# A change to a kernel

A Trainium2 kernel in Tile for eight cores. Each change is traced through the code before it is run; then its result is given, and at the end why.

## The inputs

From the reference program:

~~~python
kernel_name = 'mk_hybrid_d1_jaxref_r8_67a14b'
~~~

The reference program's inputs, by name, type and shape, before any split over the cores:

~~~text
L0_attn_a_x: bfloat16 [2, 2048, 128]
L0_attn_a_norm_w: bfloat16 [128]
L0_attn_a_in_proj_w: bfloat16 [772, 128]
L0_attn_a_conv_w: bfloat16 [256, 4]
L0_attn_a_conv_b: bfloat16 [256]
L0_attn_a_A_log: bfloat16 [4]
L0_attn_a_D: bfloat16 [4]
L0_attn_a_dt_bias: bfloat16 [4]
L0_attn_a_out_proj_w: bfloat16 [128, 256]
L0_attn_b_Wq: bfloat16 [128, 128]
L0_attn_b_Wk: bfloat16 [128, 128]
L0_attn_b_Wv: bfloat16 [128, 128]
L0_attn_b_Wo: bfloat16 [128, 128]
L0_ffn_norm_g: bfloat16 [128]
L0_ffn_norm_b: bfloat16 [128]
L0_ffn_slot_g: bfloat16 [128]
L0_ffn_slot_b: bfloat16 [128]
L0_ffn_scale: bfloat16 [1]
L0_ffn_slot_embeds: bfloat16 [16, 64, 128]
L0_ffn_Wg: bfloat16 [16, 128, 256]
L0_ffn_bg: bfloat16 [16, 256]
L0_ffn_Wu: bfloat16 [16, 128, 256]
L0_ffn_bu: bfloat16 [16, 256]
L0_ffn_Wd: bfloat16 [16, 256, 128]
L0_ffn_bd: bfloat16 [16, 128]
~~~

## The kernel

This version passes the check below. Parts that the changes do not touch are left out, as marked.

~~~python
import numpy as np
import ml_dtypes
from concourse import masks, mybir
import concourse.bass as bass
A = mybir.ActivationFunctionType
O = mybir.AluOpType
AX = mybir.AxisListType
BF = mybir.dt.bfloat16
F32 = mybir.dt.float32
ALL8 = [list(range(8))]
EXPSET = "natural_log_exp_and_others"
NEGBIG = -30000.0
def input_shard_spec():
    e8 = ("core_a", "core_b", "hbm")
    return {
        "L0_attn_a_x": ("core_a", ("core_b", "hbm"), None),
        "L0_ffn_slot_embeds": (e8, None, None),
        "L0_ffn_Wg": (e8, None, None),
        "L0_ffn_bg": (e8, None),
        "L0_ffn_Wu": (e8, None, None),
        "L0_ffn_bu": (e8, None),
        "L0_ffn_Wd": (e8, None, None),
        "L0_ffn_bd": (e8, None),
    }
# ... lines 25 to 35 left out
    off, parts, at = {}, [], 0
# ... lines 37 to 42 left out
def _sels():
    sel = np.zeros((4, 640))
    for i in range(4):
        sel[i, i * 128:(i + 1) * 128] = 1
    sel[0, 512:576] = 1
    sel[1, 576:640] = 1
    return sel.astype(ml_dtypes.bfloat16)
def _table():
    t = np.zeros((8, 36), np.float32)
    for p in range(8):
        q, b = p % 4, p // 4
        if q:
            t[p, p - 1] = 1
        for j in range(4):
            for i in range(4):
                t[p, 8 + j * 4 + i] = 1.0 if j < i < q else 0.0
            t[p, 24 + j] = 0.0 if j < q else NEGBIG
            t[p, 28 + 4 * b + j] = 1.0 if j < q else 0.0
    return t
def kernel(tc, ins, outs):
    nc = tc.nc
    V, S, G, P = nc.vector, nc.scalar, nc.gpsimd, nc.tensor
    out = outs[0]
    I = lambda n: ins["L0_" + n]
# ... lines 67 to 75 left out
    ):
# ... lines 77 to 79 left out
        def T(shape, dt=BF, name=None):
            cnt[0] += 1
            return sb.tile(shape, dt, name=name or f"t{cnt[0]}")
        def PS1(shape, dt=F32):
            cnt[0] += 1
            return pp.tile(shape, dt, name=f"p{cnt[0]}", tag="b1", bufs=nb1[0])
        def PS2(shape, dt=F32):
            cnt[0] += 1
            return pp.tile(shape, dt, name=f"p{cnt[0]}", tag="b2", bufs=2)
        def PSA():
            cnt[0] += 1
            return pp.tile([128, 512], F32, name=f"p{cnt[0]}", tag="acc", bufs=2)
        def PSL(shape, dt=F32):
            cnt[0] += 1
            return pp.tile(shape, dt, name=f"p{cnt[0]}", tag="L", bufs=4)
        mm = lambda o, l, r, s=True, e=True: P.matmul(o, lhsT=l, rhs=r, start=s, stop=e)
        def gather(dst, src, pattern="R p f -> S p R f", a2a=False):
            with tc.collective(replica_groups=ALL8, shared_outs=[dst], sems=1) as cc:
                kw = {"rearrange": pattern} if a2a else {"repeat": pattern}
                inc = cc.remote_dma_broadcast_einops(dst, src, remote_sem=cc.sems[0], **kw)
                cc.wait_inc(cc.sems[0], inc, acquire=[dst])
# ... lines 101 to 104 left out
        cst = T([128, cdata.shape[1]], BF, "cst")
# ... lines 106 to 108 left out
        def col(dst, src, q=nc.sync):
            q.dma_start(out=dst, in_=src)
# ... lines 111 to 118 left out
        cb = T([128, 4], F32, "cb")
        E1, E2 = 1e-5, 1e-6
# ... lines 121 to 124 left out
        ident = idt[:]
        tbl = T([128, 36], F32, "tbl")
        G.dma_start(out=tbl[:], in_=tdram[bass.ds(pid, 1), :].broadcast_to([128, 36]))
# ... lines 128 to 130 left out
        G.dma_start(out=se[:], in_=I("ffn_slot_embeds")[:, :, :].rearrange("e s d -> (e s) d"))
# ... lines 132 to 139 left out
        sels = T([4, 640], BF, "sels")
# ... lines 141 to 143 left out
        wd = T([128, 2, 2, 128], BF, "wd")
# ... lines 145 to 150 left out
        bdr = T([2, 128], BF, "bdr")
# ... lines 152 to 155 left out
        K = {n: cst[:, a:a + w] for n, (a, w) in coff.items()}
        def stats_j(st, mv, xt, j):
            V.bn_stats(st[:, j, :], xt[:, j, :])
            V.bn_aggr(mv[:, j, :], st[:, j, :])
        def stats(xt):
            st = T([128, 4, 6], F32)
            mv = T([128, 4, 2], F32)
            for j in range(4):
                stats_j(st, mv, xt, j)
            return mv
        def rsq(var, n, mult, bias):
            ln = T([128, n], F32)
            r = T([128, n], F32)
            S.activation(ln[:], var, A.Ln, bias=bias, scale=mult)
            S.activation(r[:], ln[:], A.Exp, scale=-0.5)
            return r
        def normed(xt, mv, r):
            xh = T([128, 4, 129], BF)
            G.memset(xh[:, :, 128:129], 1.0)
            nmr = T([128, 4], F32)
            V.scalar_tensor_tensor(nmr[:], mv[:, :, 0], -1.0, r[:], op0=O.mult, op1=O.mult)
            for j in (0, 2):
                V.tensor_scalar(xh[:, j, 0:128], xt[:, j, :], mv[:, j, 0:1], r[:, j:j + 1], op0=O.subtract, op1=O.mult)
            for j in (1, 3):
                S.activation(xh[:, j, 0:128], xt[:, j, :], A.Identity, bias=nmr[:, j:j + 1], scale=r[:, j:j + 1])
            return xh
        def transposed(xh):
            pt = PS1([128, 4, 128], BF)
            for j in range(4):
                P.transpose(pt[:, j, :], xh[:, j, 0:128], ident)
            return pt
        with tc.psum_pool(name="ps1", bufs=1) as pp:
            mv0 = stats(x0)
            r2 = rsq(mv0[:, :, 1], 4, 1.0 + E2, cb[:, 1:2])
            xn = normed(x0, mv0, r2)
            pt = transposed(xn)
            xnT = T([128, 515], BF, "xnT")
            xnt = xnT[:, 3:515]
            hsend = T([128, 4], BF, "hsend")
            V.tensor_copy(hsend[:], pt[:, :, 127])
            V.tensor_copy(xnt.rearrange("p (a b) -> p b a", b=4), pt[:])
            hrec = T([128, 8, 4], BF, "hrec")
            gather(hrec[:], hsend[:])
# ... lines 199 to 201 left out
            nw = nwb[:]
            pd = PS1([128, 4], BF)
            P.transpose(pd[:], wdt[:], ident[0:4, 0:4])
            wdtT = T([128, 4], BF, "wdtT")
            V.tensor_scalar(wdtT[:], pd[:], nw, None, op0=O.mult)
            pw = PS1([128, 512], BF)
            for i, c in enumerate([0, 1, 4, 5]):
                P.transpose(pw[:, 128 * i:128 * i + 128], win[:, c, :], ident)
            wT = T([128, 4, 128], BF, "wT")
            V.tensor_scalar(wT[:].rearrange("p a b -> p (a b)"), pw[:], nw, None, op0=O.mult)
# ... lines 212 to 216 left out
            for c in range(2):
                for k in range(4):
                    V.tensor_scalar(dg[:, c, k, :], ident, cwf[:, c, k:k + 1], None, op0=O.mult)
                    mm(px[:, c, k, :], win[:, 2 + c, :], dg[:, c, k, :])
            for c in range(2):
                S.activation(wx[:, c], px[:, c], A.Copy, scale=nw)
            nA = T([128, 4], F32, "nA")
            S.activation(nA[:], alog[:, 0, :], A.Exp)
            pdt = PS1([128, 4, 4])
            for j in range(4):
                mm(pdt[:, j, :], xnt[:, 128 * j:128 * j + 128], wdtT[:])
            u = T([128, 4, 4], F32)
            V.tensor_tensor(u[:], pdt[:], alog[:, 1, :].unsqueeze(1).broadcast_to([128, 4, 4]), op=O.add)
            ua = T([128, 4, 4], F32)
            S.activation(ua[:], u[:], A.Abs)
            S.activation(ua[:], ua[:], A.Exp, scale=-1.0)
            S.activation(ua[:], ua[:], A.Ln, bias=1.0)
            dt = T([128, 4, 4], F32, "dt")
            V.scalar_tensor_tensor(dt[:], u[:], 0.0, ua[:], op0=O.max, op1=O.add)
            a = T([128, 4, 4], BF, "a")
            V.scalar_tensor_tensor(a[:], dt[:], -1.0, nA[:].unsqueeze(1).broadcast_to([128, 4, 4]), op0=O.mult, op1=O.mult)
            pbt = PS1([128, 4, 128])
            for j in range(4):
                mm(pbt[:, j, :], xnt[:, 128 * j:128 * j + 128], wT[:, 2, :])
            Btok = T([128, 4, 128], BF, "Btok")
            S.copy(Btok[:], pbt[:])
            pb = PS1([128, 512])
            mm(pb[:], wT[:, 2, :], xnt)
            BT = T([128, 512], BF, "BT")
            S.copy(BT[:], pb[:])
            pc = PS1([128, 512])
            mm(pc[:], wT[:, 3, :], xnt)
            CT = T([128, 512], BF, "CT")
            V.tensor_copy(CT[:], pc[:])
            ones = K["tri"][:, 128:256]
            tri = K["tri"][:, 0:128]
            pW = PS1([128, 4, 4, 4])
            mm(pW[:], K["suf"], a[:].unsqueeze(2).broadcast_to([128, 4, 4, 4]), True, False)
            for m in range(1, 4):
                mm(pW[:, 0:m, m:4, :], ones, a[:, m, :].unsqueeze(1).unsqueeze(1).broadcast_to([128, m, 4 - m, 4]), False, m == 3)
            W = T([128, 4, 4, 4], F32, "W")
            S.activation(W[:], pW[:], A.Exp)
            WD = T([128, 4, 4], F32, "WD")
            V.tensor_tensor(WD[:], W[:, :, 3, :], dt[:], op=O.mult)
            pT = PS1([128, 4])
            for j in range(4):
                mm(pT[:], ones, a[:, j, :], j == 0, j == 3)
# ... lines 264 to 266 left out
            hm2 = T([128, 3], F32)
            V.tensor_reduce(hm2[:], hm1[:], axis=AX.X, op=O.add)
            V.tensor_copy(xnT[:, 0:3], hm2[:])
            cvf = T([128, 4], F32, "cvf")
            V.tensor_copy(cvf[:, 0:2], convb[:])
            for hh in range(2):
                V.tensor_copy(cvf[64 * hh:64 * hh + 64, 2:4], alog[64 * hh:64 * hh + 64, 2, hh::2])
            xcT = T([128, 2, 512], BF, "xcT")
            zs = T([128, 2, 512], BF, "zs")
# ... lines 276 to 279 left out
            for c in range(2):
                for i, k in enumerate([3, 2, 1, 0]):
                    mm(pxc[:, c, :], wx[:, c, k, :], xnT[:, k:k + 512], i == 0, i == 3)
                S.activation(xcT[:, c, :], pxc[:, c, :], A.Silu, bias=cvf[:, c:c + 1])
            S.activation(zs[:], pz[:], A.Silu)
            S.preload_act_table_set(EXPSET)
            pxt = PS1([128, 4, 2, 128], BF)
            for c in range(2):
                for j in range(4):
                    P.transpose(pxt[:, j, c, :], xcT[:, c, 128 * j:128 * j + 128], ident)
            pxv = pxt[:].rearrange("p j c (g d) -> p (j c g) d", g=2)
            dxe = T([128, 4, 4, 64], BF, "dxe")
            V.tensor_tensor(dxe[:].rearrange("p j h d -> p (j h) d"), pxv,
                            WD[:].rearrange("p j h -> p (j h)").unsqueeze(2).broadcast_to([128, 16, 64]), op=O.mult)
            pS = PS1([128, 256])
            for j in range(4):
                mm(pS[:], Btok[:, j, :], dxe[:, j].rearrange("p h d -> p (h d)"), j == 0, j == 3)
# ... lines 297 to 309 left out
            for j in range(1, 4):
                G.tensor_tensor(dxl[j - 1][:], dtx[:, 0:j], W[:, 0:j, j - 1, :].unsqueeze(3).broadcast_to([128, j, 4, 64]), op=O.mult)
            pG = PS1([128, 4, 128])
            for j in range(4):
                mm(pG[:, j, :], BT[:, 128 * j:128 * j + 128], CT[:, 128 * j:128 * j + 128])
            Gs = T([128, 4, 128], BF, "Gs")
            V.tensor_copy(Gs[:], pG[:])
            M = T([128, 4, 4, 128], BF, "M")
            py = PS2([128, 2, 512])
            for j in range(4):
                pL = PS1([128, 4, 128])
                mm(pL[:], K["ntri"], a[:, j, :].unsqueeze(2).broadcast_to([128, 4, 128]), True, False)
                mm(pL[:], ident, K["neg"].unsqueeze(1).broadcast_to([128, 4, 128]), False, False)
                for h in range(4):
                    mm(pL[:, h, :], a[:, j, h:h + 1].broadcast_to([128, 128]), tri, False, h == 3)
                Ej = T([128, 4, 128], BF)
                S.activation(Ej[:], pL[:], A.Exp)
# ... lines 327 to 338 left out
            Hl = T([128, 3, 256], BF, "Hl")
            S.copy(Hl[:], pH[:, 0:3, :])
            for j in range(4):
                for h in range(4):
# ... lines 343 to 351 left out
            for c in range(2):
                V.scalar_tensor_tensor(ya[:, c, :], xcT[:, c, :], cvf[:, 2 + c:3 + c], py[:, c, :], op0=O.mult, op1=O.add)
            V.tensor_tensor(ya[:], ya[:], zs[:], op=O.mult)
            pyl = PS2([128, 2, 512])
# ... lines 356 to 360 left out
            V.memset(yb[:, :, 0:128], 0.0)
            po = PS1([128, 2, 128], BF)
            for c in range(2):
                P.transpose(po[:, c, :], wout[:, 128 * c:128 * c + 128], ident)
            woT = T([128, 2, 128], BF, "woT")
            S.copy(woT[:], po[:])
            r1 = rsq(mv0[:, :, 1], 4, 1.0, cb[:, 0:1])
            rp = T([128, 4], F32)
            nm = T([128, 4], F32)
            V.tensor_scalar(rp[:], r1[:], 1.0, None, op0=O.add)
            V.scalar_tensor_tensor(nm[:], mv0[:, :, 0], -1.0, r1[:], op0=O.mult, op1=O.mult)
            xres = T([128, 4, 128], F32, "xres")
            for j in range(4):
                G.tensor_scalar(xres[:, j, :], x0[:, j, :], rp[:, j:j + 1], nm[:, j:j + 1], op0=O.mult, op1=O.add)
            V.tensor_copy(vf[:, 1:6], vec[:, 1:6])
            st = T([128, 6], F32)
            smv = T([128, 2], F32)
            V.bn_stats(st[:], se[:])
            V.bn_aggr(smv[:], st[:])
            sr = rsq(smv[:, 1:2], 1, 1.0, cb[:, 0:1])
            seh = T([128, 128], BF)
            V.tensor_scalar(seh[:], se[:], smv[:, 0:1], sr[:], op0=O.subtract, op1=O.mult)
            pse = PS1([128, 128], BF)
            P.transpose(pse[:], seh[:], ident)
            sgb = T([128, 2], F32)
            V.scalar_tensor_tensor(sgb[:], vf[:, 3:5], -1.0, vf[:, 5:6].broadcast_to([128, 2]), op0=O.mult, op1=O.mult)
            seT1 = T([128, 128], BF, "seT1")
            V.tensor_scalar(seT1[:], pse[:], sgb[:, 0:1], sgb[:, 1:2], op0=O.mult, op1=O.add)
            seT = T([128, 8, 128], BF, "seT")
            gather(seT[:], seT1[:])
# ... lines 391 to 397 left out
            for r_ in range(8):
                G.tensor_scalar(lmask[:, r_, :], ident, tbl[:, 28 + r_:29 + r_], None, op0=O.mult)
            pq = PS1([128, 4, 128], BF)
            for i in range(4):
                P.transpose(pq[:, i, :], wqkvo[:, i, :], ident)
            laT = T([128, 4, 128], BF, "laT")
            V.tensor_copy(laT[:], pq[:])
            Tl = srec[:, bass.ds(bat * 4, 4), 256:264].bitcast(F32)
            wm = T([128, 3, 4, 4], F32)
            V.tensor_tensor(wm[:], Tl.rearrange("p i h -> p h i").unsqueeze(1).broadcast_to([128, 3, 4, 4]),
                            tbl[:, 8:20].rearrange("p (j i) -> p j i", i=4).unsqueeze(2).broadcast_to([128, 3, 4, 4]), op=O.mult)
            wsum = T([128, 3, 4], F32)
            V.tensor_reduce(wsum[:], wm[:], axis=AX.X, op=O.add)
            V.tensor_tensor(wsum[:], wsum[:], tbl[:, 24:27].unsqueeze(2).broadcast_to([128, 3, 4]), op=O.add)
            wx3 = T([128, 3, 4], F32)
            S.activation(wx3[:], wsum[:], A.Exp)
# ... lines 414 to 417 left out
            hwf = hw[:].rearrange("p j h d -> p j (h d)")
            V.tensor_tensor(hin[:], hwf[:, 0, :], hwf[:, 1, :], op=O.add)
            V.tensor_tensor(hin[:], hin[:], hwf[:, 2, :], op=O.add)
            pyc = PS2([128, 2, 512])
            yc = T([128, 2, 512], BF, "yc")
            pO = [PS1([128, 128]) for _ in range(4)]
            str4 = lambda t_, c, j: t_[:, c, :].rearrange("p (a b) -> p b a", b=4)[:, j, :]
            for j in range(4):
                for i, (s_, c) in enumerate((s_, c) for s_ in (ya, yb) for c in range(2)):
                    mm(pO[j][:], str4(s_, c, j), woT[:, c, :], i == 0, False)
            for c in range(2):
                mm(pyc[:, c, :], hin[:, 128 * c:128 * c + 128], CT[:])
                V.tensor_tensor(yc[:, c, :], pyc[:, c, :], Rc[:, c, :], op=O.mult)
            x1 = T([128, 4, 128], F32, "x1")
            for j in range(4):
                for c in range(2):
                    mm(pO[j][:], str4(yc, c, j), woT[:, c, :], False, c == 1)
            st1 = T([128, 4, 6], F32)
            mv1 = T([128, 4, 2], F32)
            for j in range(4):
                V.tensor_tensor(x1[:, j, :], pO[j][:], xres[:, j, :], op=O.add)
                stats_j(st1, mv1, x1, j)
        ALLE = {mybir.EngineType.DVE, mybir.EngineType.PE}
        tri64 = K["tri64"]
        zrow = kvp[0:1, 0, 0:128]
        nat = lambda ap: ap.rearrange("p (a b) -> p b a", b=4)
        def ln_pairs(xin, mv, emit_x, mult, bias, tag, wide=True):
            xh = T([128, 4, 129], BF, tag + "xh")
            if wide:
                G.memset(xh[:, :, 128:129], 1.0)
            nmr = T([128, 4], F32)
            ln = T([128, 4], F32)
            r = T([128, 4], F32)
            pt = PS1([128, 4, 128], BF)
            for q in range(2):
                s = slice(2 * q, 2 * q + 2)
                emit_x(2 * q)
                emit_x(2 * q + 1)
                S.activation(ln[:, s], mv[:, s, 1], A.Ln, bias=bias, scale=mult)
                S.activation(r[:, s], ln[:, s], A.Exp, scale=-0.5)
            for q in range(2):
                s = slice(2 * q, 2 * q + 2)
                V.scalar_tensor_tensor(nmr[:, s], mv[:, s, 0], -1.0, r[:, s], op0=O.mult, op1=O.mult)
                for j in (2 * q, 2 * q + 1):
                    if j % 2 == 0:
                        V.tensor_scalar(xh[:, j, 0:128], xin[:, j, :], mv[:, j, 0:1], r[:, j:j + 1], op0=O.subtract, op1=O.mult)
                    else:
                        S.activation(xh[:, j, 0:128], xin[:, j, :], A.Identity, bias=nmr[:, j:j + 1], scale=r[:, j:j + 1])
                for j in (2 * q, 2 * q + 1):
                    P.transpose(pt[:, j, :], xh[:, j, 0:128], ident)
            return xh, pt
        def ffn(xin, mv, emit_x, tag, last=False):
            xh, pt = ln_pairs(xin, mv, emit_x, 1.0 + E1, cb[:, 2:3], tag)
            xaT = T([128, 512], BF, tag + "xaT")
            for q in range(2):
                V.tensor_scalar(xaT[:, 256 * q:256 * q + 256], pt[:, 2 * q:2 * q + 2, :].rearrange("p b a -> p (b a)"),
                                vf[:, 1:2], vf[:, 2:3], op0=O.mult, op1=O.add)
            snf = T([128, 8, 66], F32, tag + "snd")
            snd = snf[:].bitcast(BF)
            seF = seT[:].rearrange("p a b -> p (a b)")
            Ls, Pms, pTs, PTs, pDs = {}, {}, {}, {}, {}
            def logit(t):
                Ls[t] = PSL([128, 512])
                mm(Ls[t][:], seT[:, t, :], xaT[:])
            def copyPT(t):
                PTs[t] = sb.tile([128, 4, 128], BF, name=f"PT{tag}{t}", tag="PT", bufs=3)
                if t in (2, 5):
                    S.copy(PTs[t][:], pTs[t][:])
                else:
                    V.tensor_copy(PTs[t][:], pTs[t][:])
            def disp(t):
                q, i = t // 2, t % 2
                if i == 0:
                    pDs[q] = PSA()[:, 0:258].rearrange("p (i f) -> p i f", i=2)
                for j in range(4):
                    mm(pDs[q][:, i, :], PTs[t][:, j, :], xh[:, j, :], j == 0, j == 3)
                if i:
                    e = S.copy if q < 3 else V.tensor_copy
                    e(snd[:, 2 * q:2 * q + 2, 0:128], pDs[q][:, :, 0:128])
                    (S.copy if q == 3 else V.tensor_copy)(snf[:, 2 * q:2 * q + 2, 64:65], pDs[q][:, :, 128:129])
            for t in range(4):
                logit(t)
            for s in range(10):
                if s < 8:
                    V.tensor_reduce(snf[:, s, 65:66], Ls[s][:], axis=AX.X, op=O.min)
                    Pms[s] = sb.tile([128, 512], BF, name=f"Pm{tag}{s}", tag="Pm", bufs=3)
                    S.activation(Pms[s][:], Ls[s][:], A.Exp, bias=snf[:, s, 65:66], scale=-1.0)
                if s >= 2:
                    copyPT(s - 2)
                    disp(s - 2)
                if s < 8:
                    pTs[s] = PS1([128, 4, 128], BF)
                    for j in range(4):
                        P.transpose(pTs[s][:, j, :], Pms[s][:, 128 * j:128 * j + 128], ident)
                if s + 4 < 8:
                    logit(s + 4)
            rf = T([128, 8, 66], F32, tag + "rcv")
            gather(rf[:], snf[:], "R p S f -> S p R f", True)
            rcv = rf[:].bitcast(BF)
            den = T([128, 4], F32)
            ngh = T([128, 4, 2], F32)
            ng = T([128, 4], F32)
            dnh = T([128, 4, 2], F32)
            CTk = T([128, 8, 4, 128], BF, tag + "CTk")
            pL, Cm, pC = {}, {}, {}
            def c_logit(j):
                for i in range(2):
                    pL[j, i] = PSL([128, 512])
                    mm(pL[j, i][:], xaT[:, 128 * j:128 * j + 128], seF[:, 512 * i:512 * i + 512])
            def c_max(j):
                for i in range(2):
                    V.tensor_reduce(ngh[:, j, i:i + 1], pL[j, i][:], axis=AX.X, op=O.min)
                V.tensor_tensor(ng[:, j:j + 1], ngh[:, j, 0:1], ngh[:, j, 1:2], op=O.min)
            def c_exp(j):
                Cm[j] = sb.tile([128, 8, 128], BF, name=f"Cm{tag}{j}", tag="Cm", bufs=2)
                for i in range(2):
                    S.activation(Cm[j][:, 4 * i:4 * i + 4, :].rearrange("p a b -> p (a b)"), pL[j, i][:], A.Exp, bias=ng[:, j:j + 1],
                                 scale=-1.0, accum_out=dnh[:, j, i:i + 1])
            def c_tr(j):
                pC[j] = PS1([128, 8, 128], BF)
                for t in range(8):
                    P.transpose(pC[j][:, t, :], Cm[j][:, t, :], ident)
            def c_out(j, e):
                (V.tensor_copy if e is V else S.copy)(CTk[:, :, j, :], pC[j][:])
            c_logit(0)
            c_logit(1)
            c_max(0)
            c_exp(0)
            c_max(1)
            c_tr(0)
            c_out(0, V)
            nM = T([128, 2], F32)
            nmv = rf[:, :, 65].rearrange("p (b r) -> p b r", b=2)
            V.tensor_reduce(nM[:], nmv, axis=AX.X, op=O.min)
            w = T([128, 2, 4], F32)
            V.tensor_tensor(w[:], nM[:].unsqueeze(2).broadcast_to([128, 2, 4]), nmv, op=O.subtract)
            S.activation(w[:], w[:], A.Exp)
            c_exp(1)
            c_logit(2)
            c_logit(3)
            ws = T([128, 2, 4], F32)
            V.tensor_tensor(ws[:], w[:], rf[:, :, 64].rearrange("p (b r) -> p b r", b=2), op=O.mult)
            dn = T([128, 2], F32)
            V.tensor_reduce(dn[:], ws[:], axis=AX.X, op=O.add)
            V.reciprocal(dn[:], dn[:])
            wn = T([128, 2, 4], F32)
            V.tensor_tensor(wn[:], w[:], dn[:].unsqueeze(2).broadcast_to([128, 2, 4]), op=O.mult)
            rw = T([128, 2, 4, 128], BF, tag + "rw")
            pSl = PS1([128, 2, 128])
            for b in range(2):
                V.tensor_tensor(rw[:, b], rcv[:, 4 * b:4 * b + 4, 0:128], wn[:, b].unsqueeze(2).broadcast_to([128, 4, 128]), op=O.mult)
                for r_ in range(4):
                    mm(pSl[:, b, :], rw[:, b, r_, :], ident, r_ == 0, r_ == 3)
            S.preload_act_table_set("gelu_and_others")
            sT = T([128, 2, 2, 64], BF, tag + "sT")
            pg = PSA()[:].rearrange("p (a b) -> p a b", a=4)
            pu = PSA()[:].rearrange("p (a b) -> p a b", a=4)
            mm(pg, bgu[:, 0, :], sels[0:4, 0:512], True, False)
            mm(pu, bgu[:, 1, :], sels[0:4, 0:512], True, False)
            for b in range(2):
                V.tensor_scalar(sT[:, :, b, :], pSl[:, b, :].rearrange("p (e s) -> p e s", e=2), vf[:, 1:2], vf[:, 2:3], op0=O.mult, op1=O.add)
            for p_, w_ in ((pg, wg), (pu, wu)):
                for e in range(2):
                    for f in range(2):
                        mm(p_[:, 2 * e + f, :], w_[:, e, 128 * f:128 * f + 128], sT[:, e].rearrange("p b s -> p (b s)"), False, e + f == 2)
            c_max(2)
            ga = T([128, 4, 128], BF, tag + "ga")
            hh = T([128, 4, 128], BF, tag + "hh")
            pe = PS1([128, 2, 128])
            mm(pe[:], sels[0:2, 512:640], bdr[:].unsqueeze(1).broadcast_to([2, 2, 128]), True, False)
            for e in range(2):
                sl = slice(2 * e, 2 * e + 2)
                S.activation(ga[:, sl, :], pg[:, sl, :], A.Gelu)
                V.tensor_tensor(hh[:, sl, :], ga[:, sl, :], pu[:, sl, :], op=O.mult)
                for b in range(2):
                    for f in range(2):
                        mm(pe[64 * e:64 * e + 64, b, :], hh[:, 2 * e + f, 64 * b:64 * b + 64], wd[:, e, f, :], False, b + f == 2)
            eo = T([128, 2, 4, 128], BF, tag + "eo")
            V.tensor_copy(eo[:, 0], pe[:, 0, :].unsqueeze(1).broadcast_to([128, 4, 128]))
            S.copy(eo[:, 1], pe[:, 1, :].unsqueeze(1).broadcast_to([128, 4, 128]))
            S.preload_act_table_set(EXPSET)
            ea = T([128, 8, 128], BF, tag + "ea")
            gather(ea[:], eo[:].rearrange("p b r d -> p (b r) d"), "R p S f -> S p R f", True)
            c_max(3)
            c_exp(2)
            c_tr(1)
            c_out(1, V)
            c_tr(2)
            c_exp(3)
            c_out(2, V)
            c_tr(3)
            c_out(3, S)
            V.tensor_tensor(den[:], dnh[:, :, 0], dnh[:, :, 1], op=O.add)
            rden = T([128, 4], F32)
            V.reciprocal(rden[:], den[:])
            xo = T([128, 4, 128], BF if last else F32, tag + "xo")
            st = T([128, 4, 6], F32)
            mvo = T([128, 4, 2], F32)
            pX = {}
            def out_x(j):
                pX[j] = PSL([128, 128])
                for t in range(8):
                    mm(pX[j][:], CTk[:, t, j, :], ea[:, t, :], t == 0, t == 7)
                V.scalar_tensor_tensor(xo[:, j, :], pX[j][:], rden[:, j:j + 1], xin[:, j, :], op0=O.mult, op1=O.add)
                if not last:
                    stats_j(st, mvo, xo, j)
                elif j % 2:
                    emit(xo, j // 2)
            return xo, mvo, out_x
        def emit(xo, q):
            fin = T([128, 8, 256], BF, f"fin{q}")
            gather(fin[:], xo[:, 2 * q:2 * q + 2, :].rearrange("p a b -> p (a b)"))
            ov = out.rearrange("b t d -> (b t d)").rearrange("(r p j d) -> p r (j d)", r=8, p=128, j=4)
            for h, q_ in enumerate((nc.sync, nc.scalar)):
                q_.dma_start(out=ov[:, 4 * h:4 * h + 4, 256 * q:256 * q + 256], in_=fin[:, 4 * h:4 * h + 4, :])
        def linattn(xin, mv, emit_x):
            xh, pt = ln_pairs(xin, mv, emit_x, 1.0, cb[:, 0:1], "la", False)
            xT = T([128, 512], BF, "laxT")
            V.tensor_copy(nat(xT[:])[:, 0:2], pt[:, 0:2])
            V.tensor_copy(nat(xT[:])[:, 2:4], pt[:, 2:4])
            pf, ex, rl, ft = {}, {}, {}, {}
            for i in (1, 0):
                pf[i] = PSL([128, 512])
                mm(pf[i][:], laT[:, i, :], xT[:])
            pv = PS1([128, 4, 128])
            for j in range(4):
                mm(pv[:, j, :], xT[:, 128 * j:128 * j + 128], laT[:, 2, :])
            for i in (1, 0):
                rl[i] = T([128, 512], F32)
# ... lines 647 to 649 left out
                ft[i] = T([128, 512], BF)
            kT, qT = ft[1], ft[0]
            V.tensor_copy(va[:, :, :, 0:8], pv[:].rearrange("p j (h e) -> p j h e", h=16))
            V.scalar_tensor_tensor(kT[:], pf[1][:], 0.0, ex[1][:], op0=O.max, op1=O.add)
            vaf = va[:].rearrange("p j h e -> p j (h e)")
            pk = PS1([128, 512], BF)
            for j in range(4):
                P.transpose(pk[:, 128 * j:128 * j + 128], kT[:, 128 * j:128 * j + 128], ident)
            ktok = T([128, 4, 128], BF, "ktok")
            S.copy(ktok[:].rearrange("p a b -> p (a b)"), pk[:])
            V.scalar_tensor_tensor(qT[:], pf[0][:], 0.0, ex[0][:], op0=O.max, op1=O.add)
            bm = K["bmask"]
            pKV = PS1([128, 144])
            for j in range(4):
                mm(pKV[:], ktok[:, j, :], vaf[:, j, :], j == 0, j == 3)
            qe = T([128, 4, 512], BF, "qe")
            for hh in range(3):
                V.tensor_scalar(qe[:, hh, :], qT[:], hmf[:, hh:hh + 1], None, op0=O.mult)
            S.activation(qe[:, 3, :], qT[:], A.Copy, scale=hmf[:, 3:4])
            kvs = T([128, 144], BF, "kvs")
            V.tensor_tensor(kvs[:], pKV[:], bm, op=O.mult)
            kvr = T([128, 8, 144], BF, "kvr")
            gather(kvr[:], kvs[:])
            pN = [PSA() for _ in range(2)]
            no = lambda j: pN[j // 2][:, 144 * (j % 2):144 * (j % 2) + 144]
            At = [T([128, 4, 2, 4, 64], BF, f"At{j}") for j in range(2)]
            for i in range(2):
                mm(pN[i][:, 0:288], zrow, cst[0:1, 0:288], True, False)
            tri8 = tri64.unsqueeze(1).broadcast_to([128, 8, 64])
            def intra_a(q):
                for g in range(4):
                    pA = PSL([128, 2, 4, 64])
                    for b_ in range(2):
                        for c in range(2):
                            lo = 128 * (2 * q + b_) + 64 * c
                            mm(pA[64 * c:64 * c + 64, b_], kT[32 * g:32 * g + 32, lo:lo + 64], qe[32 * g:32 * g + 32, :, lo:lo + 64])
                    pa = pA[:].rearrange("p b h t -> p (b h) t")
                    ag = At[q][:, g].rearrange("p b h t -> p (b h) t")
                    if g % 2 == 0:
                        V.tensor_tensor(ag, pa, tri8, op=O.mult)
                    else:
                        S.copy(ag, pa)
                        G.tensor_tensor(ag, ag, tri8, op=O.mult)
            def intra_b(j):
                for h in range(16):
                    for c in range(2):
                        s = slice(64 * c, 64 * c + 64)
                        mm(no(j)[s, 9 * h:9 * h + 9], At[j // 2][s, h // 4, j % 2, h % 4, :], va[s, j, h, :], False, False)
            def inter(j):
                if j:
                    mm(no(j), qT[:, 128 * j:128 * j + 128], kvp[:, j, :], False, False)
                mm(no(j)[64:128, :], qT[:, 128 * j + 64:128 * j + 128], kvh[:, j, :], False, False)
            intra_a(0)
            pP = PS1([128, 3, 144])
            for j in range(1, 4):
                for jj in range(j):
# ... lines 706 to 708 left out
            for i in range(2):
                pHs.append(PS1([128, 2, 144]))
                for b in range(2):
                    mm(pHs[i][:, b, :], ktok[0:64, 2 * i + b, :], vaf[0:64, 2 * i + b, :])
# ... lines 713 to 719 left out
            for j in range(4):
                inter(j)
            pB = PS1([128, 144])
            for r_ in range(8):
                mm(pB[:], lmask[:, r_, :], kvr[:, r_, :], r_ == 0, r_ == 7)
            kvb = T([128, 144], BF, "kvb")
            V.tensor_copy(kvb[:], pB[:])
            for j in range(4):
                if j == 2:
                    intra_b(2)
                    intra_b(3)
                mm(no(j), qT[:, 128 * j:128 * j + 128], kvb[:], False, j % 2 == 1)
            rd = T([128, 4, 16], F32)
            ot = T([128, 4, 128], BF, "ot")
            oT = T([128, 512], BF, "oT")
            for a_ in range(2):
                nv = pN[a_][:, 0:288].rearrange("p (b h e) -> p b h e", b=2, h=16)
                sl = slice(2 * a_, 2 * a_ + 2)
                V.tensor_scalar(rd[:, sl, :], nv[:, :, :, 8], 1e-8, None, op0=O.add)
                V.reciprocal(rd[:, sl, :], rd[:, sl, :])
                pt2 = PS1([128, 256], BF)
                for b_ in range(2):
                    j = 2 * a_ + b_
                    V.tensor_tensor(ot[:, j, :].rearrange("p (h e) -> p h e", h=16), nv[:, b_, :, 0:8],
                                    rd[:, j, :].unsqueeze(2).broadcast_to([128, 16, 8]), op=O.mult)
                    P.transpose(pt2[:, 128 * b_:128 * b_ + 128], ot[:, j, :], ident)
                S.copy(oT[:, 256 * a_:256 * a_ + 256], pt2[:])
            x3 = T([128, 4, 128], F32, "x3")
            st = T([128, 4, 6], F32)
            mvo = T([128, 4, 2], F32)
            def out_x(j):
                pY = PSL([128, 128])
                mm(pY[:], nat(oT[:])[:, j, :], laT[:, 3, :])
                V.tensor_tensor(x3[:, j, :], pY[:], xin[:, j, :], op=O.add)
                stats_j(st, mvo, x3, j)
            return x3, mvo, out_x
        nb1[0] = 2
        with (
            tc.psum_pool(name="ps2", bufs=1) as pp,
            tc.manual_schedule(engines=ALLE),
        ):
            y = ffn(x1, mv1, lambda j: None, "f1")
            y = linattn(*y)
            _, _, fo = ffn(*y, "f2", last=True)
            for j in range(4):
                fo(j)
~~~

## The check

Each version is built for the chip and then run in the instruction-level simulator with its race detector on. The run must end, and the outputs must be finite and agree with the reference within bounds. A version can fail by a data race, a semaphore race, a deadlock, NaN or inf, wrong values, a read of memory that it has not written, or a refusal by the build. The simulator fills memory that was never written with NaN and refuses most reads of bytes that still belong to an earlier tile. Tile gives a tile its slot at its first write; tiles of one tag take their slots in the order in which the code first writes them, while other ready work may be reordered; a deadlock over slots is found when the kernel is built.

## Change 1, to the kernel above

~~~diff
--- before.py
+++ after.py
@@ -440,8 +440,12 @@
         ALLE = {mybir.EngineType.DVE, mybir.EngineType.PE}
         tri64 = K["tri64"]
         zrow = kvp[0:1, 0, 0:128]
+        def warm(n):
+            for _ in range(n):
+                p = PSL([128, 512])
+                mm(p[:], ident, cst[:, 0:512])
         nat = lambda ap: ap.rearrange("p (a b) -> p b a", b=4)
-        def ln_pairs(xin, mv, emit_x, mult, bias, tag, wide=True):
+        def ln_pairs(xin, mv, emit_x, mult, bias, tag, nwarm, wide=True):
             xh = T([128, 4, 129], BF, tag + "xh")
             if wide:
                 G.memset(xh[:, :, 128:129], 1.0)
@@ -451,10 +455,10 @@
             pt = PS1([128, 4, 128], BF)
             for q in range(2):
                 s = slice(2 * q, 2 * q + 2)
-                emit_x(2 * q)
-                emit_x(2 * q + 1)
+                emit_x(q)
                 S.activation(ln[:, s], mv[:, s, 1], A.Ln, bias=bias, scale=mult)
                 S.activation(r[:, s], ln[:, s], A.Exp, scale=-0.5)
+            warm(nwarm)
             for q in range(2):
                 s = slice(2 * q, 2 * q + 2)
                 V.scalar_tensor_tensor(nmr[:, s], mv[:, s, 0], -1.0, r[:, s], op0=O.mult, op1=O.mult)
@@ -466,8 +470,13 @@
                 for j in (2 * q, 2 * q + 1):
                     P.transpose(pt[:, j, :], xh[:, j, 0:128], ident)
             return xh, pt
+        def stats_pair(st, mv, xt, q):
+            for j in (2 * q, 2 * q + 1):
+                V.bn_stats(st[:, j, :], xt[:, j, :])
+            for j in (2 * q, 2 * q + 1):
+                V.bn_aggr(mv[:, j, :], st[:, j, :])
         def ffn(xin, mv, emit_x, tag, last=False):
-            xh, pt = ln_pairs(xin, mv, emit_x, 1.0 + E1, cb[:, 2:3], tag)
+            xh, pt = ln_pairs(xin, mv, emit_x, 1.0 + E1, cb[:, 2:3], tag, 6)
             xaT = T([128, 512], BF, tag + "xaT")
             for q in range(2):
                 V.tensor_scalar(xaT[:, 256 * q:256 * q + 256], pt[:, 2 * q:2 * q + 2, :].rearrange("p b a -> p (b a)"),
@@ -491,10 +500,10 @@
                     pDs[q] = PSA()[:, 0:258].rearrange("p (i f) -> p i f", i=2)
                 for j in range(4):
                     mm(pDs[q][:, i, :], PTs[t][:, j, :], xh[:, j, :], j == 0, j == 3)
-                if i:
-                    e = S.copy if q < 3 else V.tensor_copy
-                    e(snd[:, 2 * q:2 * q + 2, 0:128], pDs[q][:, :, 0:128])
-                    (S.copy if q == 3 else V.tensor_copy)(snf[:, 2 * q:2 * q + 2, 64:65], pDs[q][:, :, 128:129])
+            def evac(q):
+                e = S.copy if q < 3 else V.tensor_copy
+                e(snd[:, 2 * q:2 * q + 2, 0:128], pDs[q][:, :, 0:128])
+                e(snf[:, 2 * q:2 * q + 2, 64:65], pDs[q][:, :, 128:129])
             for t in range(4):
                 logit(t)
             for s in range(10):
@@ -502,6 +511,8 @@
                     V.tensor_reduce(snf[:, s, 65:66], Ls[s][:], axis=AX.X, op=O.min)
                     Pms[s] = sb.tile([128, 512], BF, name=f"Pm{tag}{s}", tag="Pm", bufs=3)
                     S.activation(Pms[s][:], Ls[s][:], A.Exp, bias=snf[:, s, 65:66], scale=-1.0)
+                if s >= 4 and s % 2 == 0:
+                    evac(s // 2 - 2)
                 if s >= 2:
                     copyPT(s - 2)
                     disp(s - 2)
@@ -511,6 +522,7 @@
                         P.transpose(pTs[s][:, j, :], Pms[s][:, 128 * j:128 * j + 128], ident)
                 if s + 4 < 8:
                     logit(s + 4)
+            evac(3)
             rf = T([128, 8, 66], F32, tag + "rcv")
             gather(rf[:], snf[:], "R p S f -> S p R f", True)
             rcv = rf[:].bitcast(BF)
@@ -543,18 +555,21 @@
             c_logit(1)
             c_max(0)
             c_exp(0)
+            c_logit(2)
             c_max(1)
+            c_exp(1)
             c_tr(0)
-            c_out(0, V)
+            c_max(2)
+            c_logit(3)
+            c_tr(1)
+            warm(0)
             nM = T([128, 2], F32)
             nmv = rf[:, :, 65].rearrange("p (b r) -> p b r", b=2)
             V.tensor_reduce(nM[:], nmv, axis=AX.X, op=O.min)
             w = T([128, 2, 4], F32)
             V.tensor_tensor(w[:], nM[:].unsqueeze(2).broadcast_to([128, 2, 4]), nmv, op=O.subtract)
             S.activation(w[:], w[:], A.Exp)
-            c_exp(1)
-            c_logit(2)
-            c_logit(3)
+            c_exp(2)
             ws = T([128, 2, 4], F32)
             V.tensor_tensor(ws[:], w[:], rf[:, :, 64].rearrange("p (b r) -> p b r", b=2), op=O.mult)
             dn = T([128, 2], F32)
@@ -580,49 +595,53 @@
                 for e in range(2):
                     for f in range(2):
                         mm(p_[:, 2 * e + f, :], w_[:, e, 128 * f:128 * f + 128], sT[:, e].rearrange("p b s -> p (b s)"), False, e + f == 2)
-            c_max(2)
+            c_out(0, V)
             ga = T([128, 4, 128], BF, tag + "ga")
             hh = T([128, 4, 128], BF, tag + "hh")
-            pe = PS1([128, 2, 128])
-            mm(pe[:], sels[0:2, 512:640], bdr[:].unsqueeze(1).broadcast_to([2, 2, 128]), True, False)
+            pe = [PSL([128, 128]) for _ in range(2)]
+            for b in range(2):
+                mm(pe[b][:], sels[0:2, 512:640], bdr[:], True, False)
             for e in range(2):
                 sl = slice(2 * e, 2 * e + 2)
                 S.activation(ga[:, sl, :], pg[:, sl, :], A.Gelu)
                 V.tensor_tensor(hh[:, sl, :], ga[:, sl, :], pu[:, sl, :], op=O.mult)
                 for b in range(2):
                     for f in range(2):
-                        mm(pe[64 * e:64 * e + 64, b, :], hh[:, 2 * e + f, 64 * b:64 * b + 64], wd[:, e, f, :], False, b + f == 2)
+                        mm(pe[b][64 * e:64 * e + 64, :], hh[:, 2 * e + f, 64 * b:64 * b + 64], wd[:, e, f, :], False, f == 1)
             eo = T([128, 2, 4, 128], BF, tag + "eo")
-            V.tensor_copy(eo[:, 0], pe[:, 0, :].unsqueeze(1).broadcast_to([128, 4, 128]))
-            S.copy(eo[:, 1], pe[:, 1, :].unsqueeze(1).broadcast_to([128, 4, 128]))
+            V.tensor_copy(eo[:, 0], pe[0][:].unsqueeze(1).broadcast_to([128, 4, 128]))
+            S.copy(eo[:, 1], pe[1][:].unsqueeze(1).broadcast_to([128, 4, 128]))
             S.preload_act_table_set(EXPSET)
             ea = T([128, 8, 128], BF, tag + "ea")
             gather(ea[:], eo[:].rearrange("p b r d -> p (b r) d"), "R p S f -> S p R f", True)
             c_max(3)
-            c_exp(2)
-            c_tr(1)
+            c_exp(3)
             c_out(1, V)
             c_tr(2)
-            c_exp(3)
             c_out(2, V)
+            rden = T([128, 4], F32)
+            def c_den(s):
+                V.tensor_tensor(den[:, s], dnh[:, s, 0], dnh[:, s, 1], op=O.add)
+                V.reciprocal(rden[:, s], den[:, s])
+            c_den(slice(0, 3))
             c_tr(3)
             c_out(3, S)
-            V.tensor_tensor(den[:], dnh[:, :, 0], dnh[:, :, 1], op=O.add)
-            rden = T([128, 4], F32)
-            V.reciprocal(rden[:], den[:])
             xo = T([128, 4, 128], BF if last else F32, tag + "xo")
             st = T([128, 4, 6], F32)
             mvo = T([128, 4, 2], F32)
             pX = {}
-            def out_x(j):
-                pX[j] = PSL([128, 128])
-                for t in range(8):
-                    mm(pX[j][:], CTk[:, t, j, :], ea[:, t, :], t == 0, t == 7)
-                V.scalar_tensor_tensor(xo[:, j, :], pX[j][:], rden[:, j:j + 1], xin[:, j, :], op0=O.mult, op1=O.add)
-                if not last:
-                    stats_j(st, mvo, xo, j)
-                elif j % 2:
-                    emit(xo, j // 2)
+            def out_x(q):
+                if q:
+                    c_den(slice(3, 4))
+                for j in (2 * q, 2 * q + 1):
+                    pX[j] = PSL([128, 128])
+                    for t in range(8):
+                        mm(pX[j][:], CTk[:, t, j, :], ea[:, t, :], t == 0, t == 7)
+                    V.scalar_tensor_tensor(xo[:, j, :], pX[j][:], rden[:, j:j + 1], xin[:, j, :], op0=O.mult, op1=O.add)
+                if last:
+                    emit(xo, q)
+                else:
+                    stats_pair(st, mvo, xo, q)
             return xo, mvo, out_x
         def emit(xo, q):
             fin = T([128, 8, 256], BF, f"fin{q}")
@@ -631,7 +650,7 @@
             for h, q_ in enumerate((nc.sync, nc.scalar)):
                 q_.dma_start(out=ov[:, 4 * h:4 * h + 4, 256 * q:256 * q + 256], in_=fin[:, 4 * h:4 * h + 4, :])
         def linattn(xin, mv, emit_x):
-            xh, pt = ln_pairs(xin, mv, emit_x, 1.0, cb[:, 0:1], "la", False)
+            xh, pt = ln_pairs(xin, mv, emit_x, 1.0, cb[:, 0:1], "la", 5, False)
             xT = T([128, 512], BF, "laxT")
             V.tensor_copy(nat(xT[:])[:, 0:2], pt[:, 0:2])
             V.tensor_copy(nat(xT[:])[:, 2:4], pt[:, 2:4])
@@ -677,19 +696,20 @@
                 mm(pN[i][:, 0:288], zrow, cst[0:1, 0:288], True, False)
             tri8 = tri64.unsqueeze(1).broadcast_to([128, 8, 64])
             def intra_a(q):
-                for g in range(4):
-                    pA = PSL([128, 2, 4, 64])
-                    for b_ in range(2):
-                        for c in range(2):
-                            lo = 128 * (2 * q + b_) + 64 * c
-                            mm(pA[64 * c:64 * c + 64, b_], kT[32 * g:32 * g + 32, lo:lo + 64], qe[32 * g:32 * g + 32, :, lo:lo + 64])
-                    pa = pA[:].rearrange("p b h t -> p (b h) t")
-                    ag = At[q][:, g].rearrange("p b h t -> p (b h) t")
-                    if g % 2 == 0:
-                        V.tensor_tensor(ag, pa, tri8, op=O.mult)
-                    else:
-                        S.copy(ag, pa)
-                        G.tensor_tensor(ag, ag, tri8, op=O.mult)
+                pA = [PSL([128, 2, 4, 64]) for _ in range(4)]
+                for b_ in range(2):
+                    for c in range(2):
+                        lo = 128 * (2 * q + b_) + 64 * c
+                        for g in range(4):
+                            mm(pA[g][64 * c:64 * c + 64, b_], kT[32 * g:32 * g + 32, lo:lo + 64], qe[32 * g:32 * g + 32, :, lo:lo + 64])
+                pa = [p_[:].rearrange("p b h t -> p (b h) t") for p_ in pA]
+                ag = [At[q][:, g].rearrange("p b h t -> p (b h) t") for g in range(4)]
+                for g in (1, 2, 3):
+                    S.copy(ag[g], pa[g])
+                G.tensor_tensor(ag[1], ag[1], tri8, op=O.mult)
+                V.tensor_tensor(ag[0], pa[0], tri8, op=O.mult)
+                for g in (2, 3):
+                    V.tensor_tensor(ag[g], ag[g], tri8, op=O.mult)
             def intra_b(j):
                 for h in range(16):
                     for c in range(2):
@@ -747,11 +767,12 @@
             x3 = T([128, 4, 128], F32, "x3")
             st = T([128, 4, 6], F32)
             mvo = T([128, 4, 2], F32)
-            def out_x(j):
-                pY = PSL([128, 128])
-                mm(pY[:], nat(oT[:])[:, j, :], laT[:, 3, :])
-                V.tensor_tensor(x3[:, j, :], pY[:], xin[:, j, :], op=O.add)
-                stats_j(st, mvo, x3, j)
+            def out_x(q):
+                for j in (2 * q, 2 * q + 1):
+                    pY = PSL([128, 128])
+                    mm(pY[:], nat(oT[:])[:, j, :], laT[:, 3, :])
+                    V.tensor_tensor(x3[:, j, :], pY[:], xin[:, j, :], op=O.add)
+                stats_pair(st, mvo, x3, q)
             return x3, mvo, out_x
         nb1[0] = 2
         with (
@@ -761,5 +782,5 @@
             y = ffn(x1, mv1, lambda j: None, "f1")
             y = linattn(*y)
             _, _, fo = ffn(*y, "f2", last=True)
-            for j in range(4):
-                fo(j)
+            for q in range(2):
+                fo(q)
~~~

### Trace

1. Hunks in order.
 - `warm(n)`: n `PSL` tiles (tag "L", 4 slots), each written by one matmul and never read.
 - `ln_pairs`: new `nwarm`; `emit_x(q)` once per pair; `warm(nwarm)` between the loops.
 - `stats_pair`: two `bn_stats`, then two `bn_aggr`.
 - `evac(q)`: the copies out of `pDs[q]` (tag "acc", 2 slots) move to s = 4, 6, 8 and after the loop.
 - Second half of `ffn`: `c_logit`, `c_max`, `c_exp`, `c_tr` are moved earlier; `c_out(0, V)` is moved later (tag "b1", 2 slots; tag "L"; tag "Cm", 2 slots).
 - `pe` becomes two `PSL` tiles, with a bias matmul each.
 - `c_den` splits `den`/`rden`; `out_x` works by pair in `ffn` and `linattn`.
 - `intra_a`: four `pA` tiles at once, the g loop innermost, masks divided between G and V.
 - The last loop calls `fo(q)` for two pairs.

2. `warm`. Operands: `ident` and `cst[:, 0:512]`, both bf16 in SBUF; the output is 512 fp32, one bank, start and stop both set. `_consts` is partly left out, but `K` slices from `cst` include `tri` (256 wide or more), `suf` and `ntri`, used as 128-wide stationaries, and `neg` (128 wide): 640 columns or more. Does an unread tile hold its slot? Its only accessor is its matmul, so its release follows that matmul. Six tiles over four slots pass on PE alone. `warm(0)` emits nothing.

3. Pair statistics. For q = 0, `out_x(0)` writes x columns 0 and 1 and their `mvo`; `S.activation(ln[:, s], mv[:, s, 1] ...)` then reads columns 0:2. For q = 1 it is 2:4. In the first `ffn` the lambda writes nothing, and `mv1` was filled before. The reads are covered.

4. `evac` against tag "acc". `disp(0)` at s=2 and `disp(1)` at s=3 fill `pDs[0]`; `evac(0)` is at s=4, before `disp(2)`. `pDs[1]` fills at s=4, 5 and is copied at s=6; `pDs[2]` fills at s=6, 7 and is copied at s=8; `pDs[3]` fills at s=8, 9 and is copied after the loop. `pDs[2]` takes the slot of `pDs[0]`, released by copies issued at s=4. All of `snf` columns 0:66 are written before `gather(rf[:], snf[:], ...)`. No cycle appears here, and both slots are free again for `pg` and `pu`.

5. Tag "L" in the second half. `c_logit(0)` and `c_logit(1)` take four slots. `c_logit(2)` needs the `pL[0, i]` released: their readers are `c_max(0)` and `c_exp(0)`, both issued earlier. `c_logit(3)` needs `pL[1, i]` released: `c_max(1)` and `c_exp(1)` are earlier. The two `pe` tiles need `pL[2, i]` released: `c_max(2)` and `c_exp(2)` are earlier. Tag "Cm": `Cm[2]` needs `Cm[0]` read by `c_tr(0)`, `Cm[3]` needs `Cm[1]` read by `c_tr(1)`, each earlier. Both tags close.

6. Tag "b1". `nb1[0] = 2` is set before pool "ps2", so `PS1` has two slots. The bank total is b1 2 + acc 2 + L 4 = 8, the whole of PSUM by the Trainium skill's PSUM page, so no spare bank exists. In the new order:
 - `c_tr(0)`: `pC[0]` takes one slot; [128, 8, 128] bf16 is 2 KiB, a bank.
 - `c_tr(1)`: `pC[1]` takes the other slot.
 - `pSl = PS1([128, 2, 128])`, on lines the diff leaves unchanged, is the third tile. Its first write is `mm(pSl[:, b, :], rw[:, b, r_, :], ident, ...)` with b = 0, r_ = 0.
 Which read releases `pC[0]`? Only `c_out(0, V)`, a vector copy into `CTk[:, :, 0, :]`. It used to follow `c_tr(0)` directly; it now stands after the gate and up matmuls. `c_out(1, V)`, the only read of `pC[1]`, comes later still, after the `ea` gather.

7. Can `c_out(0, V)` run ahead of that point? Between `pSl` and it on the vector engine stands `V.tensor_scalar(sT[:, :, b, :], pSl[:, b, :]...)`, which reads `pSl`. The region is `tc.manual_schedule(engines=ALLE)` with `ALLE = {DVE, PE}`, whose plain meaning is that these two engines keep the written order. The Trainium skill describes the vector queue as strict FIFO, so on the machine a copy behind a blocked `tensor_scalar` cannot overtake it. The chain is then:
 - the `pSl` matmul waits for the slot of `pC[0]`;
 - that slot waits for `c_out(0, V)`;
 - `c_out(0, V)` waits behind the `sT` operation on DVE;
 - the `sT` operation waits for the `pSl` matmul.
 This is a cycle. It is met in the first call, `ffn(x1, mv1, ..., "f1")`. An earlier b1 tile gives no help: the `pTs` were all copied out and `pC[0]`, `pC[1]` are the two latest.

8. Check against the old order: `c_tr(0)`, `c_out(0, V)`, then `pSl` and `pe` in b1, and `c_tr(1)` only after the gather. At most two b1 tiles were pending there. The new order has three pending with two slots, so the count disagrees by exactly one. Moving `pe` to "L" does not help, because it comes after `pSl`.

9. The `pe` tiles. The bias matmul starts all 128 partitions of `pe[b]`, columns 0:128; the later writes accumulate into partitions 64e to 64e+63 with stop at f == 1. Two banks, one start each, so no start clears the other's bits. `sels[0:2, 512:640]` and `bdr[:]` both have two partitions. Legal.

10. `c_den(slice(0, 3))` reads `dnh[:, 0:3]`, written by `c_exp(0..2)`; `c_den(slice(3, 4))` in `out_x(1)` reads column 3 after `c_exp(3)`. `rden` columns 0 and 1 are used at q = 0, and 2 and 3 at q = 1. Covered.

11. `intra_a`. Four `pA` tiles fill the four L slots; row tiles g = 0..3 each have their own bank, which satisfies the skill's rule on different row tiles writing one bank. All of `ag[1..3]` is copied by S before masking, and G touches only SBUF. `pA[0]` is read by V. The mask still multiplies every g once. Closed.

12. Ranking: the b1 cycle of steps 6 and 7 comes first and depends on no timing, provided that DVE keeps written order; only `manual_schedule` leaving DVE free to hoist `c_out(0, V)` would avoid it. The other hunks close. The forecast is a slot deadlock, found when the kernel is built.

Verdict before the run: it deadlocks (chance of passing: 8 in 100).

### Result

The version deadlocked.

~~~text
concourse.bass_interp.DeadlockException: Deadlock detected!
Tile p186_840 (needed by I-842, InstMatmult from kernel.py::95) is waiting for a slot of tag 'b1' of pool 'ps2' (bufs=2); all of that tag's slots are held by p176_799, p179_815.
If the tiles on a line above must be live at the same time, raise bufs= for their tag or give some of them another tag.
Core 0, ins I-843, InstMatmult from kernel.py::95 deadlocked waiting for instruction I-842, InstMatmult from kernel.py::95 to start in instruction I-843
Core 0, ins I-844, InstMatmult from kernel.py::95 deadlocked waiting for instruction I-843, InstMatmult from kernel.py::95 to start in instruction I-844
~~~

## Trying a fix

Steps 6 and 7 found it: waiting `p186_840` is `pSl`, first written by I-842; holders `p176_799` and `p179_815` are `pC[0]` and `pC[1]`. The repair must put `c_out(0, V)` ahead of `sT` on DVE; before the `nM` reduction it needs nothing gathered.

~~~diff
--- before.py
+++ after.py
@@ -563,4 +563,5 @@
             c_logit(3)
             c_tr(1)
+            c_out(0, V)
             warm(0)
             nM = T([128, 2], F32)
@@ -596,5 +597,4 @@
                     for f in range(2):
                         mm(p_[:, 2 * e + f, :], w_[:, e, 128 * f:128 * f + 128], sT[:, e].rearrange("p b s -> p (b s)"), False, e + f == 2)
-            c_out(0, V)
             ga = T([128, 4, 128], BF, tag + "ga")
             hh = T([128, 4, 128], BF, tag + "hh")
~~~

`pSl` now takes the slot that `c_out(0, V)` frees. `pC[2]` can follow once `sT` has read `pSl`, and `pC[3]` after `c_out(1, V)`; b1 never needs three slots. No tile is added. The remaining risk is a fault behind the first, in the L tiles of `intra_a`, in `evac` or in left-out lines of `linattn`; the printed order closes those slots, so a pass is likely. Chance of passing: 88 in 100.

The patched version passed the check.

The run confirms the cure, for the simulated check only, not on a chip: `c_out(0, V)` empties `pC[0]` before `pSl` needs its slot. The change's late place for that copy is given up, and it now precedes the `nM` reduction on DVE. The cause's "must put `c_out(0, V)` ahead of `sT` on DVE" is too strong: moving `c_tr(1)` below the `pSl` matmuls, still ahead of `c_exp(3)`, would also free a slot by the code.

## Why change 1 failed

The rule that decides the case comes from the code and the message: a tile cannot be first written while every slot of its tag waits for a read that is ordered behind a read of that same new tile. Before the change `c_out(0, V)` directly followed `c_tr(0)`, and `c_tr(1)` came only after the `ea` gather, so `pSl` always found a free slot.

On a chip. The build stops while the instructions are being ordered, so no program exists and nothing reaches a chip.

The trace in hindsight. The forecast was right. Steps 6 and 7 decided it. Step 2 is false where it says "Six tiles over four slots pass on PE alone": in "f2" the four `pY` tiles hold the slots of "L" first, and `V.tensor_tensor(x3[:, j, :], pY[:], ...)` on DVE releases them; in `linattn` the `pX` tiles of "f1" stand in the same way. Those reads are written before `warm`, so no cycle follows. The failing result settles step 12's doubt whether DVE might hoist `c_out(0, V)`: it did not. The pass of the patched version bears out that the other hunks close their slots as they stand together.

To carry over. When a change delays the read that releases a tile, or brings the first write of another tile of its tag ahead of that read, count the tiles of the tag first written between that tile and the read. Check that none that must wait for its slot has a read of its own that is ordered ahead of the releasing read, as on an engine kept in written order.
